# A change to a kernel

A Trainium2 kernel in raw Bass. Each change is traced through the code before it is run; then its result is given, and at the end why.

## The inputs

From the reference program:

~~~python
kernel_name = 'mk_decoder_postln_d1_seqx_r4_7557f7'
~~~

The reference program's inputs, by name, type and shape:

~~~text
x: float32 [16, 128, 1024]
ctx_4096: float32 [16, 128, 1024]
L0_attn_w_q: float32 [1024, 1024]
L0_attn_w_k: float32 [1024, 1024]
L0_attn_w_v: float32 [1024, 1024]
L0_attn_w_out: float32 [1024, 1024]
L0_xattn_weight: float32 [128, 128, 3]
L0_ffn_w_gate: float32 [2752, 1024]
L0_ffn_w_up: float32 [2752, 1024]
L0_ffn_w_down: float32 [1024, 2752]
~~~

## The kernel

This version passes the check below. Parts that the changes do not touch are left out, as marked.

~~~python
from contextlib import ExitStack
import numpy as np
import concourse.bass as bass
from concourse import mybir
P = 128
B, S, D = 16, 128, 1024
H, HD = 16, 64
KT = D // P
I = 2752
IT = -(-I // P)
HALF = 512
WCH = 16
CW = D * I // WCH // P
WPB = 8
PASS = 3 * WCH // WPB
PITCH = 1032
MAGIC = 12582912.0
FIT = 2.0 ** 14
FOLD = 2.0 ** -21
EPS_LN, EPS_Q, EPS_COS = 1e-5, 1e-5, 1e-8
ALU = mybir.AluOpType
ACT = mybir.ActivationFunctionType
F32 = mybir.dt.float32
BF16 = mybir.dt.bfloat16
F16 = mybir.dt.float16
# ... lines 26 to 28 left out
AX_X = mybir.AxisListType.X
RADD = bass.bass_isa.ReduceOp.add
RMAX = bass.bass_isa.ReduceOp.max
CHUNKS = [(c * HALF, min(HALF, I - c * HALF)) for c in range(-(-I // HALF))]
HT_USES = ((0, 6), (6, 12), (12, 17), (17, 22))
HQ_NEEDS = [-(-min(hi * P, I) * 4 // I) for _, hi in HT_USES]
def apart(eng):
    eng.nop(nofuse=True)
class Steps:
    def __init__(self, eng, sem):
        self.eng, self.sem, self.start, self.turn, self.n = eng, sem, 0, 0, 0
    def done(self, ins):
        ins.then_inc(self.sem, 1)
        self.n += 1
        return self.n
    def wait(self, n):
        self.eng.wait_ge(self.sem, self.start + self.turn + n)
    def loop(self, turn, per):
        self.start, self.turn, self.n, self.per = self.start + self.n, turn * per, 0, per
    def end_loop(self, turns, name):
        if self.n != self.per:
            raise ValueError(f"{name}: {self.n} steps in a turn, {self.per} said")
        self.start, self.turn, self.n = self.start + turns * self.per, 0, 0
DVE_TURN = {"sum": 17, "cut": 27, "plain": 17}
POOL_TURN = {"sum": 10, "cut": 10, "plain": 10}
DVE_TURN2 = 23
def decoder(nc, x, ctx, wqT, wkT, wvT, woT, w_ffn, conv_w, cos, sin, causal, ident, select, out):
    x1_dram = nc.dram_tensor("x1_scratch", (B, S, D), F32, kind="Internal").ap()
    sim_dram = nc.dram_tensor("sim_scratch", (B, 3, 3, PITCH), BF16, kind="Internal").ap()
    tern_dram = nc.dram_tensor("ternary_scratch", (3 * WCH, P, CW), U8, kind="Internal").ap()
    with ExitStack() as stack:
        phase1 = ExitStack()
        where = [stack]
        def sb(name, shape, dt):
            return where[0].enter_context(nc.sbuf_tensor(name, shape, dt))
        def sem(name):
            return stack.enter_context(nc.semaphore(name))
        ps = stack.enter_context(nc.psum_tensor("ps", [P, 8, HALF], F32))
        idf = sb("idf", [P, P], F32)
        idb = sb("idb", [P, P], BF16)
        idh = sb("idh", [P, P], F16)
        expo = sb("expo", [P, 2, 9], F32)
        wsc = sb("wsc", [P, 3], F32)
        magic = sb("magic", [P, 1], F32)
        wqkv = sb("wqkv", [P, 3 * KT * D], F32)
        wqkv_v = wqkv[:].rearrange("p (m k n) -> p m k n", m=3, k=KT)
        wqkv_h = wqkv[:].bitcast(F16).rearrange("p (m k a n) -> p m k a n", m=3, k=KT, a=2)
        w8 = wqkv[:].bitcast(FP8)
        gate8 = w8[:, 0:KT * I].rearrange("p (k n) -> p k n", k=KT)
# ... lines 78 to 83 left out
        def hquarter(a, buf=hbuf):
            return buf[:, a * (I // 4):(a + 1) * (I // 4)]
        where[0] = phase1
        wo = sb("wo", [P, KT, D], F32)
        wo_h = wo[:].rearrange("p k n -> p (k n)").bitcast(F16).rearrange("p (k a n) -> p k a n", k=KT, a=2)
        wsq = sb("wsq", [P, 4, KT], F32)
        wnorm = sb("wnorm", [P, 4, 4], F32)
        wboth = sb("wboth", [P, 2], F32)
        cosb = sb("cosb", [P, HD], F32)
        sinb = sb("sinb", [P, 2, HD // 2], F32)
        maskb = sb("maskb", [P, P], F32)
        x_in = sb("x_in", [P, D], F32)
        parts = sb("parts", [P, 2, D], F16)
        xT = sb("xT", [P, 2, KT, P], F16)
        xfit = sb("xfit", [P, 8], F32)
        undo = sb("undo", [P, 3, 2], F32)
        rope_c = sb("rope_c", [P, HALF], F32)
        rope_s = sb("rope_s", [P, HALF], F32)
        q = sb("q", [P, D], F32)
        k = sb("k", [P, D], F32)
        v = sb("v", [P, D], F32)
        qkT = sb("qkT", [P, 2, 4, P], F32)
        prob = sb("prob", [P, 2, 4, P], F32)
        probT = sb("probT", [P, 2, 4, P], F32)
        negmax = sb("negmax", [P, 2, 4], F32)
        rowsum = sb("rowsum", [P, H], F32)
        rinv = sb("rinv", [P, H], F32)
        o = sb("o", [P, D], F32)
        oT = sb("oT", [P, 2, KT, P], F16)
        xres = sb("xres", [P, D], F32)
        stats = sb("stats", [P, 2, 6], F32)
        mv = sb("mv", [P, 2], F32)
        rstd = sb("rstd", [P, 2], F32)
        ctx9 = sb("ctx9", [P, 9, P], F32)
        sq = sb("sq", [P, 9, P], F32)
        nsq = sb("nsq", [P, 9], F32)
        dot = sb("dot", [P, 8], F32)
        simw = sb("simw", [P, 8, 16], F32)
        simp = sb("simp", [P, 3, 2, 8], BF16)
        zrow = sb("zrow", [P, 4], BF16)
        wch = sb("wch", [P, 2, CW], F32)
        below = sb("below", [P, CW], FP8)
        tern = sb("tern", [P, 2, CW], FP8)
        abs_part = sb("abs_part", [P, 3 * WCH], F32)
        abs_sum = sb("abs_sum", [P, 4], F32)
        abs_all = sb("abs_all", [P, 4], F32)
        thr_all = sb("thr_all", [P, PASS], F32)
        thr = sb("thr", [P, 2], F32)
        fresh = [t[:].rearrange("p a t n -> p (a t n)") for t in (prob, probT, qkT)] + [o[:]]
        fresh_h = [t.bitcast(F16).rearrange("p (a n) -> p a n", a=2) for t in fresh]
        phase1.close()
        where[0] = stack
        x1p = sb("x1p", [P, D + 2], F32)
        sims = sb("sims", [9, D], BF16)
        selb = sb("selb", [9, 3, P], BF16)
        self32 = sb("self32", [9, 3, P], F32)
        convw = sb("convw", [P, 3, P], F32)
        x2n = sb("x2n", [P, D], F32)
        x2c = sb("x2c", [P, D], F32)
        xrnd = sb("xrnd", [P, D], F32)
        xq = sb("xq", [P, D], BF16)
        xqT = sb("xqT", [P, KT, P], BF16)
        silu = sb("silu", [P, 2, HALF], F32)
        hT = sb("hT", [P, IT, P], BF16)
        y = sb("y", [P, D], F32)
        hmax = sb("hmax", [P, 8], F32)
        amax = sb("amax", [P, 4], F32)
        xscale = sb("xscale", [P, 4], F32)
        hscale = sb("hscale", [P, 4], F32)
        stats2 = sb("stats2", [P, 2, 6], F32)
        mv2 = sb("mv2", [P, 2], F32)
        rstd2 = sb("rstd2", [P, 2], F32)
        const_in = sem("const_in")
        w_in = [[sem(f"w{m}_in{h}") for h in range(2)] for m in "qkvo"]
        w_squared = sem("w_squared")
        w_norm = sem("w_norm")
        w_norm_all = sem("w_norm_all")
        w_scale = sem("w_scale")
        w_high = sem("w_high")
        w_parts = sem("w_parts")
        w_split = sem("w_split")
        x_max = sem("x_max")
        x_max_all = sem("x_max_all")
        x_scale = sem("x_scale")
        parts_high = sem("parts_high")
        parts_ready = sem("parts_ready")
        set_up = sem("set_up")
        x_loaded = sem("x_loaded")
        xres_loaded = sem("xres_loaded")
        x1_stored = sem("x1_stored")
        ctx_loaded = sem("ctx_loaded")
        ctx_squared = sem("ctx_squared")
        norms_ready = sem("norms_ready")
        dots_ready = sem("dots_ready")
        ctx_mult = sem("ctx_mult")
        sims_ready = sem("sims_ready")
        sims_stored = sem("sims_stored")
        tr_full = [sem("tr_full0"), sem("tr_full1")]
        tr_free = [sem("tr_free0"), sem("tr_free1")]
        pj_full = [sem("pj_full0"), sem("pj_full1")]
        pj_free = [sem("pj_free0"), sem("pj_free1")]
        roped = sem("roped")
        scores_full = sem("scores_full")
        scores_free = sem("scores_free")
        max_ready = sem("max_ready")
        prob_ready = sem("prob_ready")
        pv_full = sem("pv_full")
        o_ready = sem("o_ready")
        var_ready = sem("var_ready")
        rstd_ready = sem("rstd_ready")
        x1_ready = sem("x1_ready")
        wch_loaded = [sem("wch_loaded0"), sem("wch_loaded1")]
        wch_free = [sem("wch_free0"), sem("wch_free1")]
# ... lines 197 to 225 left out
        def tr_pair(b, j):
            return 91 + j if isinstance(b, int) and b == B - 1 else b * 6 + (2 + j)
        def pj_uses(n, j):
            return j // 2 if isinstance(n, int) and n == 0 else n * 4 + (j // 2 - 1)
        def pj_out(b):
            return 4 * B - 1 if isinstance(b, int) and b == B - 1 else b * 4 + 6
        def o_parts(b):
            return 2 * B if isinstance(b, int) and b == B - 1 else b * 2 + 3
        PJ, TR, SC, OB = 0, 2, 4, 6
        TH, AC = 4, 6
        def turns(eng, body, steps=None, between=None, per=None):
            for mode, lo, hi in (("sum", 0, PASS), ("cut", PASS, 2 * PASS), ("plain", 2 * PASS, B - 2)):
                if between is not None and mode == "cut":
                    between()
                if mode != "plain":
                    body(lo, mode, True, True)
                    lo += 1
                with eng.Fori(lo, hi) as b:
                    if steps is not None:
                        steps.loop(b - lo, per[mode])
                    body(b, mode, True, True)
                if steps is not None:
                    steps.end_loop(hi - lo, mode)
            body(B - 2, "plain", True, False)
            body(B - 1, "plain", False, False)
        block = stack.enter_context(nc.Block())
        @block.sync
        def _(sp):
            for dst, src in ((idf[:], ident), (cosb[:], cos), (sinb[:], sin.rearrange("p (e i) -> p e i", e=2)),
                             (maskb[:], causal)):
                sp.dma_start(dst, src).then_inc(const_in, 16)
            sp.dma_start(x_in[:], x[0]).then_inc(x_loaded, 16)
            for m, w in enumerate((wqT, wkT, wvT, woT)):
                dst = wo[:] if m == 3 else wqkv_v[:, m]
                for h in range(2):
                    sp.dma_start(dst[:, 4 * h:4 * h + 4], w.rearrange("(k p) n -> p k n", p=P)[:, 4 * h:4 * h + 4]) \
# ... lines 262 to 268 left out
            def turn(b, mode, has_next, has_next2):
                def w_load(c):
                    sp.wait_ge(wch_free[c % 2], b * (WPB // 2) + c // 2)
                    idx = b * WPB + c if mode == "sum" else (b - PASS) * WPB + c
                    sp.dma_start(wch[:, c % 2], w_ffn[bass.ds(idx, 1)].rearrange("o p n -> p (o n)")) \
                        .then_inc(wch_loaded[c % 2], 16)
                def w_store(c):
                    u = b - PASS
                    sp.wait_ge(wch_free[c % 2], b * (WPB // 2) + c // 2 + 1)
                    apart(sp)
                    sp.dma_start(tern_dram[bass.ds(u * WPB + c, 1)].rearrange("o p n -> p (o n)"), tern[:, c % 2].bitcast(U8)) \
                        .then_inc(tern_stored[c % 2], 16)
                if not has_next:
                    for w in range(2):
                        sp.wait_ge(pj_full[w], pj_uses(B - 1, 5) + 1)
                        sp.wait_ge(tern_stored[w], 16 * PASS * WPB // 2)
                    for m, w8m in enumerate((gate8, up8)):
                        src = tern_dram[m * WCH:(m + 1) * WCH].rearrange("r p n -> (r p n)").rearrange("(k p n) -> p k n", p=P, n=I)
                        for t in (0, 4):
                            sp.dma_start(w8m[:, t:t + 4].bitcast(U8), src[:, t:t + 4]).then_inc(ffn_in, 16)
                    src = tern_dram[2 * WCH:3 * WCH].rearrange("r p n -> (r p n)").rearrange("(i n) -> i n", n=D)
                    full = (IT - 1) * P
                    src_t = src[0:full].rearrange("(k p) n -> p k n", p=P)
                    for lo, hi in ((0, 7), (7, 14), (14, IT - 1)):
                        sp.dma_start(down8[:, lo:hi].bitcast(U8), src_t[:, lo:hi]).then_inc(ffn_in, 16)
                    sp.dma_start(down8[0:I - full, IT - 1].bitcast(U8), src[full:I]).then_inc(ffn_in, 16)
                if mode != "plain":
                    w_load(0)
# ... lines 297 to 316 left out
                for j, row in ((0, 1), (1, 2), (1, 0)):
                    off = 1 if row == 0 else 0
                    dst = sim_dram[bass.ds(b, 1), :, row, off:off + D].rearrange("o q (p t) -> p (o q) t", t=8)
                    sp.dma_start(dst, simp[:, :, j]).then_inc(sims_stored, 16)
                sp.wait_ge(x1_ready, b + 1)
                sp.dma_start(x1_dram[bass.ds(b, 1)].rearrange("o s d -> s (o d)"), xres[:]).then_inc(x1_stored, 16)
# ... lines 323 to 327 left out
            def load_x1(n):
                sp.dma_start(x1p[:, 1:D + 1], x1_dram[bass.ds(n, 1)].rearrange("o s d -> s (o d)")).then_inc(x1_loaded, 16)
                sp.dma_start(sims[:], sim_dram[bass.ds(n, 1), :, :, 0:D].rearrange("o q r t -> (o q r) t")).then_inc(sims_loaded, 16)
# ... lines 331 to 333 left out
            def turn2(i, load):
                if load:
                    sp.wait_ge(pair_free[0], i * 4 + 5)
                    load_x1(i + 2)
                sp.wait_ge(out_ready, i + 1)
                sp.dma_start(out[bass.ds(i, 1)].rearrange("o s d -> s (o d)"), y[:]).then_inc(out_stored, 16)
# ... lines 340 to 346 left out
        def _(pe):
            def transposes(pair, tiles, first_wait=None):
                for w in range(2):
                    pe.wait_ge(tr_free[w], pair)
                    for t in range(4):
                        ins = nc.tensor.transpose(ps[:, TR + w, t * P:(t + 1) * P], tiles[4 * w + t], idf[:])
                    ins.then_inc(tr_full[w], 1)
            def parts_T(pair, cut):
                pe.wait_ge(parts_ready, cut)
                for w in range(2):
                    pe.wait_ge(tr_free[w], pair)
                    bank = ps[:, TR + w].bitcast(F16)
                    for t in range(KT):
                        ins = nc.tensor.transpose(bank[:, t * P:(t + 1) * P], parts[:, w, t * P:(t + 1) * P], idh[:])
                    ins.then_inc(tr_full[w], 1)
            def product(bank, partsT, weights, half):
                for t in range(KT):
                    for a, w in ((0, 0), (0, 1), (1, 0)):
                        ins = nc.tensor.matmul(ps[:, bank], partsT[:, a, t], weights[:, t, w, half * HALF:(half + 1) * HALF],
                                               start=(t == 0 and a + w == 0), stop=(t == KT - 1 and a == 1))
                return ins
            def qkv(n, j):
                m, half = ((0, 0), (1, 0), (0, 1), (1, 1), (2, 0), (2, 1))[j]
                if isinstance(n, int) and n == 0:
                    pe.wait_ge(w_split, KT * (m + 1))
                if j == 0:
                    for w in range(2):
                        pe.wait_ge(tr_free[w], 1 if isinstance(n, int) and n == 0 else n * 6 - 4)
                pe.wait_ge(pj_free[j % 2], pj_uses(n, j))
                product(PJ + j % 2, xT, wqkv_h[:, m], half).then_inc(pj_full[j % 2], 1)
            def turn(b, mode, has_next, has_next2):
                def proj(j):
                    if has_next:
                        qkv(b + 1, j)
                def qk_T(u):
                    pe.wait_ge(roped, b * 4 + (2 * u + 2))
                    transposes(tr_pair(b, u), [s[:, (4 * u + t) * P:(4 * u + t + 1) * P] for s in (q, k) for t in range(4)])
                def scores(u):
                    for w in range(2):
                        pe.wait_ge(tr_free[w], tr_pair(b, u) + 1)
                    pe.wait_ge(scores_free, b * 4 + 2 * u)
                    for t in range(4):
                        for r in range(2):
                            ins = nc.tensor.matmul(ps[:, SC + r, t * P:(t + 1) * P], qkT[64 * r:64 * r + 64, 0, t],
                                                   qkT[64 * r:64 * r + 64, 1, t], start=True, stop=True)
                    ins.then_inc(scores_full, 1)
                def prob_T(u):
                    pe.wait_ge(prob_ready, b * 2 + (u + 1))
                    transposes(tr_pair(b, 2 + u), [prob[:, r, t] for r in range(2) for t in range(4)])
# ... lines 396 to 424 left out
                for c in range(2):
                    pe.wait_ge(pj_free[c], pj_out(b))
                    product(PJ + c, oT, wo_h, c).then_inc(pj_full[c], 1)
                    if c == 0 and has_next2:
                        parts_T(tr_pair(b, 5), b * 2 + 4)
# ... lines 430 to 433 left out
            parts_T(1, 2)
            pe.wait_ge(w_split, KT * 4)
            turns(pe, turn)
            def spread(n, kk):
# ... lines 438 to 448 left out
            def conv(n, uses):
                if not (isinstance(uses, int) and uses == 0):
                    pe.wait_ge(pair_free[0], uses)
                for kk in range(3):
                    pe.wait_ge(weighed, n * 3 + (kk + 1))
                    for c in range(2):
                        ins = nc.tensor.matmul(ps[:, c], convw[:, kk], prodG[:, kk, c * HALF:(c + 1) * HALF],
                                               start=(kk == 0), stop=(kk == 2))
                ins.then_inc(pair_full[0], 1)
            def xq_T(n, uses):
                pe.wait_ge(xq_ready, n + 1)
                if not (isinstance(uses, int) and uses == 0):
                    pe.wait_ge(pair_free[1], uses)
                bank = ps[:, 2].bitcast(BF16)
                for t in range(KT):
                    ins = nc.tensor.transpose(bank[:, t * P:(t + 1) * P], xq[:, t * P:(t + 1) * P], idb[:])
                ins.then_inc(pair_full[1], 1)
            def turn2(i, has_next):
# ... lines 467 to 492 left out
                for t in range(IT):
                    if t in (0, 12):
                        for w in range(2):
                            pe.wait_ge(trh_free[w], i * 2 + (1 if t == 0 else 2))
                        apart(pe)
                    if t == 19 and has_next:
# ... lines 499 to 514 left out
        def _(act):
            def copy_bank1(pair, dst):
                act.wait_ge(tr_full[1], pair + 1)
                nc.scalar.copy(dst, ps[:, TR + 1].rearrange("p (t n) -> p t n", t=4)).then_inc(tr_free[1], 1)
            def low_out(pair, dst):
                act.wait_ge(tr_full[1], pair + 1)
                nc.scalar.copy(dst, ps[:, TR + 1].bitcast(F16).rearrange("p (t n) -> p t n", n=P)).then_inc(tr_free[1], 1)
            def high_x(n, cuts):
                act.wait_ge(x_scale, n + 1)
                act.wait_ge(tr_full[1], cuts)
                nc.scalar.mul(parts[:, 0], x_in[:], xfit[:, 4:5]).then_inc(parts_high, 1)
            def v_chunk(n, c):
                act.wait_ge(pj_full[c], pj_uses(n, 4 + c) + 1)
                act.wait_ge(pv_full, n * 2)
                nc.scalar.mul(v[:, c * HALF:(c + 1) * HALF], ps[:, PJ + c], FOLD).then_inc(pj_free[c], 1)
            def turn(b, mode, has_next, has_next2):
                def abs_chunk(c):
                    if mode == "sum":
                        act.wait_ge(wch_loaded[c % 2], b * (16 * WPB // 2) + 16 * (c // 2 + 1))
                        nc.scalar.activation(wch[:, c % 2], wch[:, c % 2], ACT.Abs,
                                             accum_out=abs_part[:, bass.ds(b * WPB + c, 1)]).then_inc(wch_free[c % 2], 1)
                def exps(u):
                    for r in range(2):
                        act.wait_ge(max_ready, b * 4 + (2 * u + r + 1))
                        for t in range(4):
                            h = 8 * u + 2 * t + r
                            ins = nc.scalar.activation(prob[:, r, t], prob[:, r, t], ACT.Exp, scale=undo[:, 0, 0:1],
                                                       bias=negmax[:, r, t:t + 1], accum_out=rowsum[:, h:h + 1])
                    ins.then_inc(prob_ready, 1)
# ... lines 544 to 554 left out
                exps(1)
                abs_chunk(2)
                abs_chunk(3)
                act.wait_ge(pv_full, b * 2 + 1)
                copy_bank1(tr_pair(b, 3), probT[:, 1])
                abs_chunk(4)
                abs_chunk(5)
                act.wait_ge(o_ready, b * 2 + 2)
                act.wait_ge(tr_full[1], b * 6 + 2 if not isinstance(b, int) else min(6 * b + 2, 6 * B - 5))
                nc.scalar.copy(parts[:, 0], o[:]).then_inc(parts_high, 1)
                if has_next:
                    v_chunk(b + 1, 0)
                low_out(tr_pair(b, 4), oT[:, 1])
                if has_next2:
                    high_x(b + 2, tr_pair(b, 4) + 1)
                if has_next:
                    v_chunk(b + 1, 1)
                abs_chunk(6)
                abs_chunk(7)
                if has_next2:
                    low_out(tr_pair(b, 5), xT[:, 1])
            def square(m, t):
                if t % 4 == 0:
                    act.wait_ge(w_in[m][t // 4], 16)
                if KT * m + t:
                    act.wait_ge(w_squared, KT * m + t)
                nc.scalar.activation(sq[:, 0:8].rearrange("p a n -> p (a n)"), wo[:, t] if m == 3 else wqkv_v[:, m, t],
                                     ACT.Square, accum_out=wsq[:, m, t:t + 1]).then_inc(w_squared, 1)
            def high_w(m, t):
                n = KT * m + t
                act.wait_ge(w_scale, m + 1)
                if n >= 4:
                    act.wait_ge(w_split, n - 3)
                nc.scalar.mul(fresh_h[n % 4][:, 0], wo[:, t] if m == 3 else wqkv_v[:, m, t], wnorm[:, m, 2:3]).then_inc(w_high, 1)
            act.wait_ge(x_scale, 1)
            nc.scalar.mul(parts[:, 0], x_in[:], xfit[:, 4:5]).then_inc(parts_high, 1)
            for t in range(KT):
                square(0, t)
            low_out(0, xT[:, 1])
            for m in range(4):
                for t in range(KT):
                    if t % 2 == 0:
                        high_w(m, t)
                    if m < 3:
                        square(m + 1, t)
                if m == 2:
                    high_x(1, 1)
            v_chunk(0, 0)
            v_chunk(0, 1)
            low_out(1, xT[:, 1])
            turns(act, turn)
            def round_x(n):
                act.wait_ge(xs_ready, n + 1)
                nc.scalar.activation(xrnd[:], x2n[:], ACT.Identity, scale=xscale[:, 0:1], bias=magic[:, 0:1]) \
                    .then_inc(x_rounded, 1)
            def turn2(i, has_next):
                for c, (at, n) in enumerate(CHUNKS):
                    w = c % 2
                    act.wait_ge(pair_full[w], i * 4 + (2 + c // 2))
                    nc.scalar.activation(silu[:, w, 0:n], ps[:, 2 * w, 0:n], ACT.Silu, scale=xscale[:, 1:2]) \
                        .then_inc(silu_ready, 1)
                act.wait_ge(hs_ready, i + 1)
                for a in (0, 2):
                    nc.scalar.activation(hquarter(a), hquarter(a), ACT.Identity,
                                         scale=hscale[:, 0:1], bias=magic[:, 0:1]).then_inc(h_rounded, 1)
                if has_next:
                    round_x(i + 1)
            act.wait_ge(set_up2, 4)
            round_x(0)
            turn2(0, True)
            with act.Fori(1, B - 1) as i:
                turn2(i, True)
            turn2(B - 1, False)
        @block.vector
        def _(dve):
            st = Steps(dve, dve_steps)
            def copy_bank0(pair, dst):
                dve.wait_ge(tr_full[0], pair + 1)
                nc.vector.tensor_copy(dst, ps[:, TR].rearrange("p (t n) -> p t n", t=4)).then_inc(tr_free[0], 1)
            def rope(n, j):
                dve.wait_ge(pj_full[j % 2], pj_uses(n, j) + 1)
                dve.wait_ge(roped, n * 4 + j)
                src = ps[:, PJ + j % 2]
                nc.vector.scalar_tensor_tensor(out=rope_c[:].rearrange("p (h d) -> p h d", d=HD),
                                               in0=src.rearrange("p (h d) -> p h d", d=HD), scalar=FOLD,
                                               in1=cosb[:].unsqueeze(1).broadcast_to([P, 8, HD]), op0=ALU.mult, op1=ALU.mult)
                src = src.rearrange("p (h i e) -> p e h i", i=HD // 2, e=2)
                dst = rope_s[:].rearrange("p (h i e) -> p e h i", i=HD // 2, e=2)
                for e in range(2):
                    ins = nc.vector.scalar_tensor_tensor(out=dst[:, e], in0=src[:, 1 - e], scalar=FOLD,
                                                         in1=sinb[:, e].unsqueeze(1).broadcast_to([P, 8, HD // 2]),
                                                         op0=ALU.mult, op1=ALU.mult)
                ins.then_inc(pj_free[j % 2], 1)
            def high_out(pair, dst):
                dve.wait_ge(tr_full[0], pair + 1)
                nc.vector.tensor_copy(dst, ps[:, TR].bitcast(F16).rearrange("p (t n) -> p t n", n=P)).then_inc(tr_free[0], 1)
            def power(dst, src):
                return nc.vector.tensor_scalar(dst.bitcast(U32), src.bitcast(U32), 0x7F800000, None, ALU.bitwise_and)
            def x_maximum(n):
                dve.wait_ge(x_loaded, n * 16 + 16)
                if not (isinstance(n, int) and n == 0):
                    dve.wait_ge(x_max_all, n)
                nc.vector.tensor_reduce(xfit[:, 0:1], x_in[:], AX_X, ALU.max, apply_absolute_value=True).then_inc(x_max, 1)
            def x_factors(n):
                dve.wait_ge(x_max_all, n + 1)
                s = st.done(nc.vector.tensor_scalar(xfit[:, 1:2], xfit[:, 6:7], 1e-30, None, ALU.max))
                st.wait(s)
                s = st.done(power(xfit[:, 2:3], xfit[:, 1:2]))
                st.wait(s)
                s = st.done(nc.vector.reciprocal(xfit[:, 3:4], xfit[:, 2:3]))
                st.wait(s)
                nc.vector.tensor_scalar(xfit[:, 4:5], xfit[:, 3:4], FIT, None, ALU.mult).then_inc(x_scale, 1)
                s = st.done(nc.vector.tensor_scalar(xfit[:, 5:6], xfit[:, 2:3], 1.0 / FIT / FOLD, None, ALU.mult))
                st.wait(s)
            def x_undo(slot):
                st.done(nc.vector.scalar_tensor_tensor(out=undo[:, slot, 0:1], in0=xfit[:, 5:6], scalar=xfit[:, 5:6],
                                                       in1=wboth[:, 0:1], op0=ALU.mult, op1=ALU.mult))
                s = st.done(nc.vector.tensor_scalar(undo[:, slot, 1:2], xfit[:, 5:6], wboth[:, 1:2], None, ALU.mult))
                st.wait(s)
            def low_x(n, cut):
                dve.wait_ge(parts_high, cut)
                nc.vector.scalar_tensor_tensor(out=parts[:, 1], in0=x_in[:], scalar=xfit[:, 4:5], in1=parts[:, 0],
                                               op0=ALU.mult, op1=ALU.subtract).then_inc(parts_ready, 1)
            def thresholds():
                dve.wait_ge(wch_free[1], PASS * WPB // 2)
                dve.wait_ge(wch_free[0], PASS * WPB // 2)
                nc.vector.reduce_sum(abs_sum[:, 0:3], abs_part[:].rearrange("p (m c) -> p m c", m=3), AX_X).then_inc(abs_done, 1)
                dve.wait_ge(abs_summed, 1)
                s = st.done(nc.vector.tensor_scalar(wsc[:], abs_all[:, 0:3], 1.0 / (D * I), EPS_Q, ALU.mult, ALU.max))
                st.wait(s)
                s = st.done(nc.vector.tensor_scalar(thr_all[:].rearrange("p (m c) -> p m c", m=3),
                                                    wsc[:].unsqueeze(2).broadcast_to([P, 3, PASS // 3]), 0.5, None, ALU.mult))
                st.wait(s)
            def turn(b, mode, has_next, has_next2):
                def cut_chunk(c):
                    if mode == "cut":
                        u = b - PASS
                        if c == 0:
                            s = st.done(nc.vector.tensor_copy(thr[:, 0:1], thr_all[:, bass.ds(u, 1)]))
                            st.wait(s)
                            s = st.done(nc.vector.tensor_scalar(thr[:, 1:2], thr[:, 0:1], -1.0, None, ALU.mult))
                            st.wait(s)
                        dve.wait_ge(wch_free[(c + 1) % 2], b * (WPB // 2) + (c + 1) // 2)
                        dve.wait_ge(wch_loaded[c % 2], b * (16 * WPB // 2) + 16 * (c // 2 + 1))
                        apart(dve)
                        s = st.done(nc.vector.tensor_scalar(below[:], wch[:, c % 2], thr[:, 1:2], None, ALU.is_lt, saturate=False))
                        st.wait(s)
                        dve.wait_ge(tern_stored[c % 2], u * (16 * WPB // 2) + 16 * (c // 2))
                        apart(dve)
                        nc.vector.scalar_tensor_tensor(out=tern[:, c % 2], in0=wch[:, c % 2], scalar=thr[:, 0:1], in1=below[:],
                                                       op0=ALU.is_gt, op1=ALU.subtract, saturate=False).then_inc(wch_free[c % 2], 1)
                def mask_max(u):
                    dve.wait_ge(scores_full, b * 2 + (u + 1))
                    dve.wait_ge(tr_full[1], b * 6 if u == 0 else tr_pair(b, 2) + 1)
                    for r in range(2):
                        n = b * 4 + (2 * u + r + 1)
# ... lines 711 to 717 left out
                def normalise(u):
                    dve.wait_ge(pv_full, b * 2 + (u + 1))
                    s = st.done(nc.vector.reciprocal(rinv[:, 8 * u:8 * u + 8], rowsum[:, 8 * u:8 * u + 8]))
                    st.wait(s)
                    if u == 0:
                        dve.wait_ge(tr_full[1], b * 6 + 1)
                    nc.vector.tensor_tensor(o[:, u * HALF:(u + 1) * HALF].rearrange("p (h d) -> p h d", d=HD),
                                            ps[:, OB + u].rearrange("p (h d) -> p h d", d=HD),
                                            rinv[:, 8 * u:8 * u + 8].unsqueeze(2).broadcast_to([P, 8, HD]), ALU.mult) \
                        .then_inc(o_ready, 1)
# ... lines 728 to 731 left out
                copy_bank0(tr_pair(b, 1), qkT[:, 0])
                cut_chunk(0)
                if has_next:
                    rope(b + 1, 1)
                dve.wait_ge(pv_full, b * 2)
                copy_bank0(tr_pair(b, 2), probT[:, 0])
                mask_max(1)
                dve.wait_ge(ctx_squared, b + 1)
                dve.wait_ge(sims_ready, b)
                nc.vector.reduce_sum(nsq[:], sq[:], AX_X).then_inc(norms_ready, 1)
                cut_chunk(1)
                normalise(0)
                copy_bank0(tr_pair(b, 3), probT[:, 0])
                if has_next:
                    rope(b + 1, 2)
                if has_next2:
                    x_maximum(b + 2)
                cut_chunk(2)
                if has_next:
                    rope(b + 1, 3)
                normalise(1)
                cut_chunk(3)
                dve.wait_ge(parts_high, o_parts(b))
                nc.vector.tensor_tensor(parts[:, 1], o[:], parts[:, 0], ALU.subtract).then_inc(parts_ready, 1)
                dve.wait_ge(ctx_mult, b + 1)
                nc.vector.reduce_sum(dot[:], sq[:, 0:8], AX_X).then_inc(dots_ready, 1)
                if has_next2:
                    x_factors(b + 2)
                dve.wait_ge(pj_full[1], b * 4 + 3)
                high_out(tr_pair(b, 4), oT[:, 0])
                cut_chunk(4)
                if has_next2:
                    low_x(b + 2, b * 2 + 4)
                    x_undo(2)
                for c in range(5, WPB):
                    cut_chunk(c)
                dve.wait_ge(xres_loaded, b * 16 + 16)
                for c in range(2):
                    dve.wait_ge(pj_full[c], pj_out(b) + 1)
                    half = xres[:, c * HALF:(c + 1) * HALF]
                    nc.vector.scalar_tensor_tensor(out=half, in0=ps[:, PJ + c], scalar=undo[:, 0, 1:2], in1=half,
                                                   op0=ALU.mult, op1=ALU.add).then_inc(pj_free[c], 1)
                    dve.wait_ge(pj_free[c], pj_out(b) + 1)
                    s = st.done(nc.vector.bn_stats(stats[:, c], half))
                    if c == 0 and has_next2:
                        high_out(tr_pair(b, 5), xT[:, 0])
                if has_next:
                    st.wait(st.done(nc.vector.tensor_copy(undo[:, 0], undo[:, 1])))
                if has_next2:
                    s = st.done(nc.vector.tensor_copy(undo[:, 1], undo[:, 2]))
                st.wait(s)
                apart(dve)
                s = st.done(nc.vector.bn_aggr(mv[:], stats[:].rearrange("p a b -> p (a b)")))
                st.wait(s)
                nc.vector.tensor_scalar(rstd[:, 0:1], mv[:, 1:2], EPS_LN, None, ALU.add).then_inc(var_ready, 1)
                dve.wait_ge(rstd_ready, b + 1)
                nc.vector.tensor_scalar(xres[:], xres[:], mv[:, 0:1], rstd[:, 1:2], ALU.subtract, ALU.mult) \
                    .then_inc(x1_ready, 1)
            def w_power(m):
                dve.wait_ge(w_squared, KT * (m + 1))
                nc.vector.reduce_sum(wnorm[:, m, 0:1], wsq[:, m], AX_X).then_inc(w_norm, 1)
                dve.wait_ge(w_norm_all, m + 1)
                st.wait(st.done(power(wnorm[:, m, 1:2], wnorm[:, m, 1:2])))
                st.wait(st.done(nc.vector.reciprocal(wnorm[:, m, 2:3], wnorm[:, m, 1:2])))
                st.done(nc.vector.tensor_scalar(wnorm[:, m, 3:4], wnorm[:, m, 1:2], 1.0 / FIT, None, ALU.mult))
                nc.vector.tensor_scalar(wnorm[:, m, 2:3], wnorm[:, m, 2:3], FIT, None, ALU.mult).then_inc(w_scale, 1)
                dve.wait_ge(w_scale, m + 1)
            def split_w(m, tiles):
                for t in tiles:
                    n = KT * m + t
                    src = wo[:, t] if m == 3 else wqkv_v[:, m, t]
                    if n >= 4:
                        dve.wait_ge(w_split, n - 3)
                    if t % 2 == 0:
                        dve.wait_ge(w_high, n // 2 + 1)
                    else:
                        st.wait(st.done(nc.vector.tensor_scalar(fresh_h[n % 4][:, 0], src, wnorm[:, m, 2:3], None, ALU.mult)))
                    nc.vector.scalar_tensor_tensor(out=fresh_h[n % 4][:, 1], in0=src, scalar=wnorm[:, m, 2:3],
                                                   in1=fresh_h[n % 4][:, 0], op0=ALU.mult, op1=ALU.subtract).then_inc(w_parts, 1)
            nc.vector.memset(expo[:], -0.5).then_inc(set_up, 1)
            nc.vector.memset(zrow[:], 0.0).then_inc(set_up, 1)
            nc.vector.memset(magic[:], MAGIC)
            nc.vector.memset(ctx9[96:128, 8:9], 0.0)
            dve.wait_ge(const_in, 64)
            nc.vector.tensor_copy(idh[:], idf[:])
            nc.vector.tensor_copy(idb[:], idf[:]).then_inc(set_up, 1)
            x_maximum(0)
            x_factors(0)
            low_x(0, 1)
            st.wait(st.done(nc.vector.tensor_copy(xfit[:, 7:8], xfit[:, 5:6])))
            high_out(0, xT[:, 0])
            w_power(0)
            split_w(0, range(KT))
            x_maximum(1)
            w_power(1)
            split_w(1, range(KT))
            w_power(2)
            x_factors(1)
            rope(0, 0)
            split_w(2, range(4))
            rope(0, 1)
            split_w(2, range(4, KT))
            w_power(3)
            low_x(1, 2)
            rope(0, 2)
            split_w(3, range(4))
            rope(0, 3)
            split_w(3, range(4, KT))
            dve.wait_ge(pj_full[1], 3)
            high_out(1, xT[:, 0])
            st.done(nc.vector.scalar_tensor_tensor(out=wboth[:, 0:1], in0=wnorm[:, 0, 3:4], scalar=HD ** -0.5,
                                                   in1=wnorm[:, 1, 3:4], op0=ALU.mult, op1=ALU.mult))
            st.wait(st.done(nc.vector.tensor_tensor(wboth[:, 1:2], wnorm[:, 2, 3:4], wnorm[:, 3, 3:4], ALU.mult)))
            x_undo(1)
            st.done(nc.vector.scalar_tensor_tensor(out=undo[:, 0, 0:1], in0=xfit[:, 7:8], scalar=xfit[:, 7:8],
                                                   in1=wboth[:, 0:1], op0=ALU.mult, op1=ALU.mult))
            st.wait(st.done(nc.vector.tensor_tensor(undo[:, 0, 1:2], xfit[:, 7:8], wboth[:, 1:2], ALU.mult)))
            turns(dve, turn, st, thresholds, DVE_TURN)
            def scale_steps(src, n, keep):
                s = st.done(nc.vector.tensor_reduce(amax[:, 0:1], src, AX_X, ALU.max, apply_absolute_value=True))
                st.wait(s)
                s = st.done(nc.vector.tensor_scalar(amax[:, 1:2], amax[:, 0:1], EPS_Q, None, ALU.max))
                st.wait(s)
                st.done(nc.vector.tensor_scalar(amax[:, 3:4], amax[:, 1:2], 1.0 / 127.0, None, ALU.mult))
                s = st.done(nc.vector.reciprocal(amax[:, 2:3], amax[:, 1:2]))
                st.wait(s)
            def norm2(buf, n, ready):
                for c in range(2):
                    s = st.done(nc.vector.bn_stats(stats2[:, c], buf[:, c * HALF:(c + 1) * HALF]))
                st.wait(s)
                apart(dve)
                s = st.done(nc.vector.bn_aggr(mv2[:], stats2[:].rearrange("p a b -> p (a b)")))
                st.wait(s)
                nc.vector.tensor_scalar(rstd2[:, 0:1], mv2[:, 1:2], EPS_LN, None, ALU.add).then_inc(var2_ready, 1)
                dve.wait_ge(rstd2_ready, n)
                return nc.vector.tensor_scalar(buf, buf, mv2[:, 0:1], rstd2[:, 1:2], ALU.subtract, ALU.mult)
            def weigh(n, kk):
                if kk == 0:
                    dve.wait_ge(x1_loaded, n * 16 + 16)
                dve.wait_ge(spread_full, n * 3 + (kk + 1))
                nc.vector.tensor_tensor(prodG[:, kk], ps[:, TH:TH + 2].rearrange("p a n -> p (a n)"),
                                        x1p[:, kk:kk + D], ALU.mult).then_inc(weighed, 1)
            def residual(n, uses):
                dve.wait_ge(pair_full[0], uses + 1)
                if not (isinstance(n, int) and n == 0):
                    dve.wait_ge(x2_copied, n)
                nc.vector.tensor_tensor(x2n[:], ps[:, 0:2].rearrange("p a n -> p (a n)"), x1p[:, 1:D + 1], ALU.add) \
                    .then_inc(pair_free[0], 1)
                dve.wait_ge(pair_free[0], uses + 1)
            def quant_x(n, norms):
                s = st.done(norm2(x2n[:], norms, None))
                st.wait(s)
                scale_steps(x2n[:], None, None)
                nc.vector.tensor_scalar(xscale[:, 0:1], amax[:, 2:3], 127.0, None, ALU.mult)
                nc.vector.tensor_scalar(xscale[:, 1:3], wsc[:, 0:2], amax[:, 3:4], None, ALU.mult).then_inc(xs_ready, 1)
                dve.wait_ge(x_rounded, n + 1)
                nc.vector.tensor_scalar(xq[:], xrnd[:], MAGIC, 127.0, ALU.subtract, ALU.min).then_inc(xq_ready, 1)
            def xqT_out(uses):
                dve.wait_ge(pair_full[1], uses + 1)
                nc.vector.tensor_scalar(xqT[:], ps[:, 2].bitcast(BF16).rearrange("p (t n) -> p t n", n=P), -128.0, None,
                                        ALU.max).then_inc(pair_free[1], 1)
            def turn2(i, has_next):
                def h_max(c):
                    at, n = CHUNKS[c]
                    dve.wait_ge(pair_free[c % 2], i * 4 + (2 + c // 2))
                    return st.done(nc.vector.tensor_reduce(hmax[:, c:c + 1], hbuf[:, at:at + n], AX_X, ALU.max,
                                                           apply_absolute_value=True))
# ... lines 899 to 915 left out
                for a in range(4):
                    if a % 2 == 0:
                        dve.wait_ge(h_rounded, i * 2 + (a // 2 + 1))
                    elif a == 1:
                        st.wait(s)
                    nc.vector.tensor_scalar(hquarter(a, hq), hquarter(a), MAGIC, 127.0, ALU.subtract, ALU.min) \
                        .then_inc(hq_ready, 1)
                for u, (lo, hi) in enumerate(HT_USES):
                    w = u % 2
                    dve.wait_ge(trh_full[w], i * 2 + (u // 2 + 1))
                    src = ps[:, TH + w].bitcast(BF16)[:, 0:(hi - lo) * P].rearrange("p (t n) -> p t n", n=P)
                    nc.vector.tensor_scalar(hT[:, lo:hi], src, -128.0, None, ALU.max).then_inc(trh_free[w], 1)
                if has_next:
                    residual(i + 1, i * 4 + 4)
# ... lines 930 to 937 left out
                dve.wait_ge(acc_free, i + 1)
                norm2(y[:], i * 2 + 3 if has_next else 2 * B, None).then_inc(out_ready, 1)
            dve.wait_ge(const2_in, 32)
            nc.vector.tensor_copy(selb[:], self32[:]).then_inc(set_up2, 1)
# ... lines 942 to 952 left out
            turn2(B - 1, False)
        @block.gpsimd
        def _(pool):
            st = Steps(pool, pool_steps)
            def rope_add(n, j):
                pool.wait_ge(pj_free[j % 2], pj_uses(n, j) + 1)
                dst = (q, k)[j % 2][:, j // 2 * HALF:(j // 2 + 1) * HALF]
                if not (isinstance(n, int) and n == 0):
                    pool.wait_ge(tr_full[j % 2], tr_pair(n - 1, j // 2) + 1)
                nc.gpsimd.tensor_tensor(dst, rope_c[:], rope_s[:], ALU.add).then_inc(roped, 1)
            def x_all(n):
                pool.wait_ge(x_max, n + 1)
                if not (isinstance(n, int) and n == 0):
                    pool.wait_ge(x_scale, n)
                apart(pool)
                nc.gpsimd.partition_all_reduce(xfit[:, 6:7], xfit[:, 0:1], P, RMAX).then_inc(x_max_all, 1)
            def w_all(m):
                pool.wait_ge(w_norm, m + 1)
                st.wait(st.done(nc.gpsimd.partition_all_reduce(wnorm[:, m, 1:2], wnorm[:, m, 0:1], P, RADD)))
                st.wait(st.done(nc.gpsimd.tensor_scalar(wnorm[:, m, 1:2], wnorm[:, m, 1:2], 1e-36, None, ALU.max)))
                st.wait(st.done(nc.gpsimd.tensor_tensor(wnorm[:, m, 2:3], wnorm[:, m, 1:2], expo[:, 0, 0:1], ALU.pow)))
                nc.gpsimd.tensor_tensor(wnorm[:, m, 1:2], wnorm[:, m, 1:2], wnorm[:, m, 2:3], ALU.mult).then_inc(w_norm_all, 1)
            def turn(b, mode, has_next, has_next2):
                if has_next:
                    rope_add(b + 1, 0)
                    rope_add(b + 1, 1)
                pool.wait_ge(ctx_loaded, b * 32 + 32)
                pool.wait_ge(norms_ready, b + 1)
                nc.gpsimd.tensor_tensor(sq[:, 0:8], ctx9[:, 0:8], ctx9[:, 1:9], ALU.mult).then_inc(ctx_mult, 1)
                if has_next2:
                    x_all(b + 2)
                if has_next:
                    rope_add(b + 1, 2)
                if has_next:
                    rope_add(b + 1, 3)
                pool.wait_ge(dots_ready, b + 1)
                floor, inv, part, self_, rest = (simw[:, s] for s in range(5))
                apart(pool)
                s = st.done(nc.gpsimd.tensor_scalar(floor[:, 0:9], nsq[:], EPS_COS ** 2, None, ALU.max))
                st.wait(s)
                s = st.done(nc.gpsimd.tensor_tensor(inv[:, 0:9], floor[:, 0:9], expo[:, 0], ALU.pow))
                st.wait(s)
                s = st.done(nc.gpsimd.tensor_tensor(part[:, 0:8], nsq[:, 0:8], inv[:, 0:8], ALU.mult))
                s = st.done(nc.gpsimd.tensor_tensor(part[:, 8:16], dot[:], inv[:, 0:8], ALU.mult))
                st.wait(s)
                s = st.done(nc.gpsimd.tensor_tensor(self_[:, 0:8], part[:, 0:8], inv[:, 0:8], ALU.mult))
                s = st.done(nc.gpsimd.tensor_tensor(self_[:, 8:16], part[:, 8:16], inv[:, 1:9], ALU.mult))
                st.wait(s)
                pool.wait_ge(sims_stored, b * 48 + 48)
                left = self_
                for a in range(3):
                    flat = simp[:, a].rearrange("p a b -> p (a b)")
                    apart(pool)
                    ins = nc.gpsimd.tensor_copy(flat, left)
                    if a == 2:
                        ins.then_inc(sims_ready, 1)
                        break
                    st.wait(st.done(ins))
                    st.wait(st.done(nc.gpsimd.tensor_tensor(rest, left, flat, ALU.subtract)))
                    left, rest = rest, part
                pool.wait_ge(var_ready, b + 1)
                nc.gpsimd.tensor_tensor(rstd[:, 1:2], rstd[:, 0:1], expo[:, 0, 0:1], ALU.pow).then_inc(rstd_ready, 1)
            def abs_total():
                pool.wait_ge(abs_done, 1)
                nc.gpsimd.partition_all_reduce(abs_all[:, 0:3], abs_sum[:, 0:3], P, RADD).then_inc(abs_summed, 1)
            def place_w(m, tiles):
                for t in tiles:
                    n = KT * m + t
                    pool.wait_ge(w_parts, n + 1)
                    nc.gpsimd.tensor_copy(wo[:, t] if m == 3 else wqkv_v[:, m, t], fresh[n % 4]).then_inc(w_split, 1)
            pool.wait_ge(set_up, 3)
            x_all(0)
            w_all(0)
            place_w(0, range(KT))
            x_all(1)
            w_all(1)
            place_w(1, range(KT))
            w_all(2)
            rope_add(0, 0)
            place_w(2, range(4))
            rope_add(0, 1)
            place_w(2, range(4, KT))
            w_all(3)
            rope_add(0, 2)
            place_w(3, range(4))
            rope_add(0, 3)
            place_w(3, range(4, KT))
            turns(pool, turn, st, abs_total, POOL_TURN)
            pool.wait_ge(x1_stored, 16 * B)
            pool.wait_ge(sims_stored, 16 * 3 * (B + 1))
            st.wait(st.done(nc.gpsimd.memset(down8[64:P, IT - 1], 0.0)))
            nc.gpsimd.memset(x1p[:, 0:1], 0.0).then_inc(set_up2, 1)
            nc.gpsimd.memset(x1p[:, D + 1:D + 2], 0.0).then_inc(set_up2, 1)
            nc.gpsimd.memset(hq[:, I:IT * P], 0.0).then_inc(set_up2, 1)
            def rstd_out(n):
                pool.wait_ge(var2_ready, n)
                nc.gpsimd.tensor_tensor(rstd2[:, 1:2], rstd2[:, 0:1], expo[:, 0, 0:1], ALU.pow).then_inc(rstd2_ready, 1)
            def copy_x2(n):
                pool.wait_ge(xs_ready, n + 1)
                apart(pool)
                nc.gpsimd.tensor_copy(x2c[:], x2n[:]).then_inc(x2_copied, 1)
            rstd_out(1)
            copy_x2(0)
            with pool.Fori(0, B - 1) as i:
                rstd_out(i * 2 + 2)
                pool.wait_ge(acc_free, i + 1)
                copy_x2(i + 1)
                rstd_out(i * 2 + 3)
            rstd_out(2 * B)
def kernel(x, ctx_4096, L0_attn_w_q, L0_attn_w_k, L0_attn_w_v, L0_attn_w_out, L0_xattn_weight, L0_ffn_w_gate,
           L0_ffn_w_up, L0_ffn_w_down):
    import concourse.bacc as bacc
    from concourse.bass_utils import run_bass_kernel_spmd
    inv_freq = (np.float32(1.0) / np.float32(10000.0) ** (np.arange(0, HD, 2, dtype=np.float32) / np.float32(HD)))
    angle = np.arange(S, dtype=np.float32)[:, None] * inv_freq.astype(np.float32)[None, :]
    sine = np.sin(angle).astype(np.float32)
    row = np.arange(P)
    select = np.zeros((9, 3, P), np.float32)
    for shift in range(3):
        for c in range(P):
# ... lines 1073 to 1090 left out
    given = [nc.dram_tensor(name, a.shape, mybir.dt.from_np(a.dtype), kind="ExternalInput").ap() for name, a in arrays.items()]
    out = nc.dram_tensor("out", (B, S, D), F32, kind="ExternalOutput").ap()
# ... lines 1093 to 1095 left out
~~~

## The check

Each version is built for the chip and then run in the instruction-level simulator with its race detector on. The run must end, and the outputs must be finite and agree with the reference within bounds. A version can fail by a data race, a semaphore race, a deadlock, NaN or inf, wrong values, a read of memory that it has not written, or a refusal by the build. The simulator fills memory that was never written with NaN and refuses most reads of bytes that still belong to an earlier tile.

## Change 1, to the kernel above

~~~diff
--- before.py
+++ after.py
@@ -130,7 +130,7 @@
         thr_all = sb("thr_all", [P, PASS], F32)
         thr = sb("thr", [P, 2], F32)
         fresh = [t[:].rearrange("p a t n -> p (a t n)") for t in (prob, probT, qkT)] + [o[:]]
-        fresh_h = [t.bitcast(F16).rearrange("p (a n) -> p a n", a=2) for t in fresh]
+        fresh = [t.bitcast(F16).rearrange("p (a n) -> p a n", a=2) for t in fresh]
         phase1.close()
         where[0] = stack
         x1p = sb("x1p", [P, D + 2], F32)
@@ -160,7 +160,6 @@
         w_norm_all = sem("w_norm_all")
         w_scale = sem("w_scale")
         w_high = sem("w_high")
-        w_parts = sem("w_parts")
         w_split = sem("w_split")
         x_max = sem("x_max")
         x_max_all = sem("x_max_all")
@@ -585,7 +584,7 @@
                 act.wait_ge(w_scale, m + 1)
                 if n >= 4:
                     act.wait_ge(w_split, n - 3)
-                nc.scalar.mul(fresh_h[n % 4][:, 0], wo[:, t] if m == 3 else wqkv_v[:, m, t], wnorm[:, m, 2:3]).then_inc(w_high, 1)
+                nc.scalar.mul(fresh[n % 4][:, 0], wo[:, t] if m == 3 else wqkv_v[:, m, t], wnorm[:, m, 2:3]).then_inc(w_high, 1)
             act.wait_ge(x_scale, 1)
             nc.scalar.mul(parts[:, 0], x_in[:], xfit[:, 4:5]).then_inc(parts_high, 1)
             for t in range(KT):
@@ -593,7 +592,7 @@
             low_out(0, xT[:, 1])
             for m in range(4):
                 for t in range(KT):
-                    if t % 2 == 0:
+                    if t % 4 != 1:
                         high_w(m, t)
                     if m < 3:
                         square(m + 1, t)
@@ -763,8 +762,8 @@
                 if has_next2:
                     low_x(b + 2, b * 2 + 4)
                     x_undo(2)
-                for c in range(5, WPB):
-                    cut_chunk(c)
+                cut_chunk(5)
+                cut_chunk(6)
                 dve.wait_ge(xres_loaded, b * 16 + 16)
                 for c in range(2):
                     dve.wait_ge(pj_full[c], pj_out(b) + 1)
@@ -775,6 +774,8 @@
                     s = st.done(nc.vector.bn_stats(stats[:, c], half))
                     if c == 0 and has_next2:
                         high_out(tr_pair(b, 5), xT[:, 0])
+                    if c == 0:
+                        cut_chunk(7)
                 if has_next:
                     st.wait(st.done(nc.vector.tensor_copy(undo[:, 0], undo[:, 1])))
                 if has_next2:
@@ -800,14 +801,17 @@
                 for t in tiles:
                     n = KT * m + t
                     src = wo[:, t] if m == 3 else wqkv_v[:, m, t]
+                    dst = wo_h[:, t] if m == 3 else wqkv_h[:, m, t]
                     if n >= 4:
                         dve.wait_ge(w_split, n - 3)
-                    if t % 2 == 0:
-                        dve.wait_ge(w_high, n // 2 + 1)
+                    if t % 4 == 1:
+                        st.wait(st.done(nc.vector.tensor_scalar(fresh[n % 4][:, 0], src, wnorm[:, m, 2:3], None, ALU.mult)))
                     else:
-                        st.wait(st.done(nc.vector.tensor_scalar(fresh_h[n % 4][:, 0], src, wnorm[:, m, 2:3], None, ALU.mult)))
-                    nc.vector.scalar_tensor_tensor(out=fresh_h[n % 4][:, 1], in0=src, scalar=wnorm[:, m, 2:3],
-                                                   in1=fresh_h[n % 4][:, 0], op0=ALU.mult, op1=ALU.subtract).then_inc(w_parts, 1)
+                        dve.wait_ge(w_high, n + 1 - (n + 2) // 4)
+                    s = st.done(nc.vector.scalar_tensor_tensor(out=fresh[n % 4][:, 1], in0=src, scalar=wnorm[:, m, 2:3],
+                                                               in1=fresh[n % 4][:, 0], op0=ALU.mult, op1=ALU.subtract))
+                    st.wait(s)
+                    nc.vector.tensor_copy(dst, fresh[n % 4]).then_inc(w_split, 1)
             nc.vector.memset(expo[:], -0.5).then_inc(set_up, 1)
             nc.vector.memset(zrow[:], 0.0).then_inc(set_up, 1)
             nc.vector.memset(magic[:], MAGIC)
@@ -1015,28 +1019,14 @@
             def abs_total():
                 pool.wait_ge(abs_done, 1)
                 nc.gpsimd.partition_all_reduce(abs_all[:, 0:3], abs_sum[:, 0:3], P, RADD).then_inc(abs_summed, 1)
-            def place_w(m, tiles):
-                for t in tiles:
-                    n = KT * m + t
-                    pool.wait_ge(w_parts, n + 1)
-                    nc.gpsimd.tensor_copy(wo[:, t] if m == 3 else wqkv_v[:, m, t], fresh[n % 4]).then_inc(w_split, 1)
             pool.wait_ge(set_up, 3)
             x_all(0)
             w_all(0)
-            place_w(0, range(KT))
             x_all(1)
-            w_all(1)
-            place_w(1, range(KT))
-            w_all(2)
-            rope_add(0, 0)
-            place_w(2, range(4))
-            rope_add(0, 1)
-            place_w(2, range(4, KT))
-            w_all(3)
-            rope_add(0, 2)
-            place_w(3, range(4))
+            for m in range(1, 4):
+                w_all(m)
+                rope_add(0, m - 1)
             rope_add(0, 3)
-            place_w(3, range(4, KT))
             turns(pool, turn, st, abs_total, POOL_TURN)
             pool.wait_ge(x1_stored, 16 * B)
             pool.wait_ge(sims_stored, 16 * 3 * (B + 1))
~~~

### Trace

1. The diff, hunk by hunk.
 - `fresh` is now the F16 view `[P, 2, 1024]` of prob, probT, qkT and o; the F32 list is gone.
 - Semaphore `w_parts` is removed.
 - ACT `high_w` writes `fresh[n % 4][:, 0]`, and it is called for `t % 4 != 1` instead of even t; it increments `w_high`.
 - DVE `turn`: `cut_chunk(7)` moves from before the `xres_loaded` wait to the end of the c == 0 trip of the output loop.
 - DVE `split_w`: the wait on `w_high` gets a new count, the low half becomes a counted step, and a new `tensor_copy` of fresh into `wo_h`/`wqkv_h` increments `w_split`.
 - Pool: `place_w` and its calls go; the prologue becomes `x_all(0)`, `w_all(0)`, `x_all(1)`, then a loop of `w_all(m)`, `rope_add(0, m - 1)` for m = 1, 2, 3, then `rope_add(0, 3)`.

2. Shapes of the view. Each of prob, probT and qkT is `[P, 2, 4, 128]` F32, that is 1024 words, or 2048 F16 elements per partition, which "p (a n) -> p a n" with a=2 splits into 2 × 1024. `o` has 1024 words as well. `wqkv_h[:, m, t]` is `[P, 2, 1024]` of F16 over the same 4096 bytes as `wqkv_v[:, m, t]`; `wo_h[:, t]` matches `wo[:, t]` likewise. The old Pool copy moved those 4096 bytes as F32 words; the DVE copy moves them as F16 to F16. Both operands are in SBUF and both start at partition 0. The operands close.

3. Counts of `w_high`. KT is 8, so `t % 4` equals `n % 4`. The ACT tiles are n = 0, 2, 3, 4, 6, 7, 8, and so on. `dve.wait_ge(w_high, n + 1 - (n + 2) // 4)` gives: n=0 → 1, n=2 → 2, n=3 → 3, n=4 → 4, n=6 → 5, n=7 → 6, n=8 → 7. The last, n=31, gives 32 − 8 = 24, the total of ACT tiles. Each agrees with the position of its tile. Does n = 1, 5 and so on lack a writer? No: DVE writes those with `tensor_scalar` and closes them with `st.wait`.

4. Hazards inside `split_w`. The new copy overwrites `src`. Its readers are the ACT Square (finished, since `w_power(m)` waits `w_squared` for KT * (m + 1)), the ACT `high_w` (finished by the `w_high` wait) or, for `t % 4 == 1`, the DVE `tensor_scalar` (finished by its own `st.wait`), and the DVE subtract (finished by `st.wait(s)`). The `st.wait(s)` is needed, because the Trainium skill states that the drain between Vector operations is no visibility fence. Slot reuse: `high_w` for n ≥ 4 waits `w_split` ≥ n − 3, which is the copy of n − 4; DVE waits the same. `w_split` is now incremented by DVE alone, once per tile, and PE's waits of `KT * (m + 1)` still name the right tiles. Nothing remaining in the printed lines waits on `w_parts`. This place closes.

5. The moved chunk. `cut_chunk(7)` adds one counted step wherever it stands, so the "cut" total of 27 is unchanged. The `s` inside it is local, and the turn's own `s` is rewritten by later `bn_stats` or copies. It follows `pj_free[0]`'s increment and `high_out`. Its waits `wch_loaded[1]` and `tern_stored[1]` depend on the SP order, which is partly left out of the listing; no verdict rests on it.

6. The Pool prologue, step by step. The suspicion: `rope_add(0, 0)` used to follow `w_all(2)`, and now it precedes it. Can it be met there? New Pool order after `x_all(1)`:
 - m=1: `w_all(1)`, then `rope_add(0, 0)`
 - m=2: `w_all(2)`, then `rope_add(0, 1)`
 - m=3: `w_all(3)`, then `rope_add(0, 2)`
 - `rope_add(0, 3)`
 
 `rope_add(0, 0)` begins with `pool.wait_ge(pj_free[j % 2], pj_uses(n, j) + 1)`; with n=0, j=0 this is `pj_free[0]` ≥ 1.

7. Who gives that first increment of `pj_free[0]`? In `rope(0, 0)`, DVE ends with `ins.then_inc(pj_free[j % 2], 1)`. The other printed incrementers are ACT's `v_chunk(0, 0)`, which waits `pj_full[0]` ≥ 3, and the output loop of `turn`, which is later. For `pj_full[0]` to reach 3, PE must run `qkv(0, 4)`, which waits `pj_free[0]` ≥ 2. So the first increment can only be DVE's `rope(0, 0)`.

8. Where does `rope(0, 0)` stand in DVE's unchanged prologue? The lines are `split_w(1, range(KT))`, `w_power(2)`, `x_factors(1)`, `rope(0, 0)`. `w_power(2)` contains `dve.wait_ge(w_norm_all, m + 1)`, so `w_norm_all` ≥ 3. That semaphore is incremented once per `w_all(m)`, by its closing `tensor_tensor` on Pool. After `w_all(0)` and `w_all(1)` its value is 2; the third increment comes from `w_all(2)`.

9. The cycle. Pool sits at `pj_free[0]` ≥ 1 before `w_all(2)`. DVE sits at `w_norm_all` ≥ 3 in `w_power(2)` before `rope(0, 0)`. Each engine runs its stream in order and blocks at its wait, so neither goes on. PE may finish `qkv(0, 0)` after `w_split` reaches 8, and ACT halts at `w_scale` ≥ 3 in `high_w(2, 0)`; neither can break it.

10. Does anything fail earlier? Up to that point DVE runs `split_w(0)`, `x_maximum(1)`, `w_power(1)`, `split_w(1)`. `x_all(1)` needs `x_max` ≥ 2, given by `x_maximum(1)`, and `x_scale` ≥ 1, given by `x_factors(0)`. `w_power(1)` needs `w_norm_all` ≥ 2, which Pool gives after `x_all(1)`. ACT's squares for m=1 run in its m=0 loop, and its `high_w` waits lag four tiles behind DVE's copies. PE's `qkv(0, 0)` reads `wqkv_h[:, 0]` after `w_split` ≥ 8. That stretch is sound, and nothing racy was found in it.

11. Later pairs of the loop have the same shape: `rope_add(0, 1)` precedes `w_all(3)` on Pool, while DVE runs `rope(0, 1)` before `w_power(3)`, so that pair would be satisfiable. Only the m=1 trip closes a cycle, and one is enough. It does not depend on timing.

12. Forecast: the split itself, the `w_high` count and the slot reuse hold. The reordered Pool prologue stops Pool and DVE against each other before the first turn, on every schedule. The moved `cut_chunk(7)` is never reached. The run is expected to end in deadlock.

Verdict before the run: it deadlocks (chance of passing: 2 in 100).

### Result

The version deadlocked.

~~~text
DeadlockException: Deadlock detected!
simulate(): machine quiescent with 56 timeline(s) still parked — deadlock:
  core 0 I-3886: parked on SemWait { wait: SyncWait { sync_type: semaphore, id: 112, ant_name: Some("w_scale"), wait_mode: sem_ge_imm, wait_value: Some(3), wait_reg: None }, receive_overhead_ns: 4 }
  core 0 I-4737: parked on SemWait { wait: SyncWait { sync_type: semaphore, id: 111, ant_name: Some("w_norm_all"), wait_mode: sem_ge_imm, wait_value: Some(3), wait_reg: None }, receive_overhead_ns: 7 }
  core 0 I-6496: parked on SemWait { wait: SyncWait { sync_type: semaphore, id: 137, ant_name: Some("pj_free0"), wait_mode: sem_ge_imm, wait_value: Some(1), wait_reg: None }, receive_overhead_ns: 35 }
[cut]
~~~

## Trying a fix

Step 9 found this fault: I-6496 is Pool on `pj_free0` at 1, I-4737 is DVE on `w_norm_all` at 3, and I-3886 is ACT on `w_scale` at 3; the rest is cut. `w_all(2)` must precede `rope_add(0, 0)`; Pool's order alone needs mending.

~~~diff
--- before.py
+++ after.py
@@ -1024,7 +1024,10 @@
             w_all(0)
             x_all(1)
-            for m in range(1, 4):
-                w_all(m)
-                rope_add(0, m - 1)
+            w_all(1)
+            w_all(2)
+            rope_add(0, 0)
+            rope_add(0, 1)
+            w_all(3)
+            rope_add(0, 2)
             rope_add(0, 3)
             turns(pool, turn, st, abs_total, POOL_TURN)
~~~

Pool now follows DVE's order: `w_power(2)`, `rope(0, 0)`, `rope(0, 1)`, `w_power(3)`, `rope(0, 2)`, `rope(0, 3)`. The calls and step counts stay the same, so no new race is expected. The main risk is the moved `cut_chunk(7)`, now behind `xres_loaded`: if SP's left-out lines load `xres` only after storing chunk 7, a second deadlock would show. That order is likely harmless, so a pass is favoured. Chance of passing: 82 in 100.

The patched version passed the check.

The pass confirms that Pool's new order ends the deadlock in the simulator; the patched version was not run on a chip. The patch cures the fault and gives up only the loop form. Moving DVE's `rope(0, 0)` ahead of `w_power(2)` would also open this cycle, but no run tested that. The forecast's risk over `xres` was a guess at left-out SP lines, and the pass did not bear it out.

## Why change 1 failed

The deciding rule is in the code: each engine's stream stops at an unmet wait, so a call may not stand ahead of one that its own wait depends on through another engine. Before the change, `w_all(2)` stood ahead of `rope_add(0, 0)`, so the waits of both calls could be met. The Trainium skill lists an unsatisfiable set of semaphore waits as a usual cause of kernel hangs, so a chip would hang too (not run).

The trace in hindsight. The trace's forecast of a deadlock was right, by the true cause; steps 6 to 9 decided it.

Step 3's count holds on recount: for n = 0, 2, 3, 4, 6, 7, 8, 10 the formula gives 1 to 8, and n = 31 gives 24. The patched version keeps that count and passes.

Step 5 left the place of `cut_chunk(7)` open because SP's lines are partly left out. The patched version leaves the chunk where the change put it, so the pass settles that for the simulator.

To carry over. When calls on one engine are put in another order, list for each call whose place relative to another changed the semaphores it waits on, find the engine that gives each, and check that the giver does not need, directly or through other engines, a call that now stands later on the waiting engine.
